# A change to a kernel

A Trainium2 kernel in raw Bass. Each change is traced through the code before it is run; then its result is given, and at the end why.

## The inputs

The reference program's inputs, by name, type and shape:

~~~text
L0_attn_x: float32 [8, 512, 128]
L0_attn_qkv_w: float32 [384, 128]
L0_attn_qkv_b: float32 [384]
L0_attn_proj_w: float32 [128, 128]
L0_attn_proj_b: float32 [128]
L0_ffn_Wqkv: float32 [6, 128, 3072]
L0_ffn_q_scale: float32 [6, 64]
L0_ffn_k_scale: float32 [6, 64]
L0_ffn_Wo: float32 [6, 1024, 128]
L0_ffn_ln_g: float32 [6, 128]
L0_ffn_ln_b: float32 [6, 128]
L0_ffn_W1: float32 [6, 128, 682]
L0_ffn_b1: float32 [6, 682]
L0_ffn_W2: float32 [6, 341, 128]
L0_ffn_b2: float32 [6, 128]
~~~

## The kernel

This version passes the check below. Parts that the changes do not touch are left out, as marked.

~~~python
import numpy as np
import concourse.bass as bass
from concourse import mybir
from contextlib import ExitStack
F32 = mybir.dt.float32
BF16 = mybir.dt.bfloat16
ALU = mybir.AluOpType
ACT = mybir.ActivationFunctionType
AX = mybir.AxisListType
D = 128
B = 8
S = 512
T = S // 128
HEADS = 16
LAYERS = 6
HD = D // HEADS
A_SCALE = 1.0 / float(np.sqrt(HD))
ROWS = 64
WD = 64
INNER = HEADS * WD
WIN = 32
HALF = 8
STEPS = 2 * T
QK_SCALE = 8.0
MASKED = -1.0e30
FF = 341
FC = [128, 128, FF - 256]
EPS = 1e-5
NVEC = 9
def flat(ap):
    return ap.rearrange("p a b -> p (a b)")
def program(nc, xT, a_wT, a_b, a_pT, a_pb, a_rope, win_rope, masks, ident_in,
            wqkv, wo, w1, w2, vecs, qk_scale, outT):
    ctx = ExitStack()
    with ctx:
        def sem(name):
            return ctx.enter_context(nc.semaphore(name))
        def sb(stack, name, shape, dt=F32):
            return stack.enter_context(nc.sbuf_tensor(name, shape, dt))
        def ps(stack, name, shape, dt=F32):
            return stack.enter_context(nc.psum_tensor(name, shape, dt))
# ... lines 42 to 44 left out
        ident = sb(ctx, "ident", [128, 128])
        ident_bf = sb(ctx, "ident_bf", [128, 128], BF16)
        mean_w = sb(ctx, "mean_w", [128, 128])
        eps_col = sb(ctx, "eps_col", [128, 1])
        mask_bf = sb(ctx, "mask_bf", [128, 128 + 2 * 256], BF16)
# ... lines 50 to 68 left out
        def alone(engine):
            engine.sem_inc(waited, 1)
# ... lines 71 to 100 left out
        def ln_finish(dve, dst, b0, v, gain=None, bias=None):
# ... lines 102 to 120 left out
        def ln_vector(dve, dst, b0, v, bank, gain=None, bias=None):
# ... lines 122 to 125 left out
        part = ExitStack()
# ... lines 127 to 136 left out
        rest = sb(part, "rest", [128, T, 2 * D])
        qk_st = sb(part, "qk_st", [128, 2, T * HEADS, ROWS], BF16)
        qkT = sb(part, "qkT", [128, 2, 2, HEADS // 2, S], BF16)
        v_a = sb(part, "v_a", [128, 2, T, HEADS, HD + 1])
        mx_a = sb(part, "mx_a", [128, 2, T, 8])
        mx_rest = sb(part, "mx_rest", [128, T, 8])
        mx_st = sb(part, "mx_st", [128, T, 2 * 3 * 4], BF16)
        mx_T = sb(part, "mx_T", [24, S], BF16)
        pT_a = sb(part, "pT_a", [128, 4, S])
        rs_a = sb(part, "rs_a", [128, T, 8])
        ao_t = sb(part, "ao_t", [128, T, D])
        ao_a = sb(part, "ao_a", [128, S])
        s1_psum = ps(part, "s1_psum", [128, 2, S])
        s2_psum = ps(part, "s2_psum", [128, 2, S])
        o_psum = ps(part, "o_psum", [128, 2, S])
        tr_psum = ps(part, "tr_psum", [128, 2, S], BF16)
        m_psum = ps(part, "m_psum", [128, S])
# ... lines 154 to 156 left out
        a_qkv = sem("a_qkv")
        a_v = sem("a_v")
# ... lines 159 to 162 left out
        rest_ready = sem("rest_ready")
        part2_ready = sem("part2_ready")
        parts_ready = sem("parts_ready")
        fill_done = sem("fill_done")
        fill_read = sem("fill_read")
        s1_done = sem("s1_done")
        max_done = sem("max_done")
        mx_step = sem("mx_step")
        mt_done = sem("mt_done")
        mt_read = sem("mt_read")
        mt_in = sem("mt_in")
        s2_done = sem("s2_done")
        p_ready = sem("p_ready")
        pv_a = sem("pv_a")
        rs_ready = sem("rs_ready")
        ao_ready = sem("ao_ready")
        aot_done = sem("aot_done")
        aot_read = sem("aot_read")
        a_out = sem("a_out")
        a_done = sem("a_done")
        UNITS1 = [(0, [0, 1, 2, 3])] + [(1, [0, 1]), (1, [2, 3])] + [(j, [e]) for j in (2, 3) for e in range(4)]
        UNITS2 = [(k, [e]) for k in (0, 1) for e in range(4)] + [(2, [0, 1]), (2, [2, 3])] + [(3, [0, 1, 2, 3])]
        NQ = len(UNITS1)
        NU = 4 * NQ
        def unit(units, p):
            quad = p // NQ
            return (quad // 2, quad % 2) + units[p % NQ]
        Q_PARTS = (slice(0, 3), slice(4, 6), slice(3, 4))
        K_PARTS = (slice(2, 5), slice(1, 6, 4), slice(0, 1))
        MROW = 6 * HD
# ... lines 193 to 198 left out
        def places(ap):
            return ap.rearrange("p (j h) r d -> p j h r d", h=HEADS)
        def since(engine, semaphore, value):
            if not (isinstance(value, int) and value < 1):
                engine.wait_ge(semaphore, value)
        def fills_before(t):
            return 0 if isinstance(t, int) and t < -1 else 8 * t + 12
        def maxima_before(t):
            return 2 * t + 2
        def slots(engine, slot):
            slot(-2, 0, True, False, False)
            slot(-1, 1, True, True, False)
            with engine.Fori(0, B // 2 - 1) as pair:
                slot(pair * 2, 0, True, True, True)
                slot(pair * 2 + 1, 1, True, True, True)
            slot(B - 2, 0, False, True, True)
            slot(B - 1, 1, False, False, True)
        FILL_AT = (1, 3, 5, 7)
        PROJ_AT = (2, 4, 6, 8)
        MAXIMA_AT = NU // 2 + 7
        PART1_AT = 20
        with nc.Block() as block:
            @block.sync
            def _(sp):
                sp.dma_start(x1[:, :, :], xT).then_inc(x_in, 16)
                sp.dma_start(ident[:, :], ident_in).then_inc(const_in, 16)
                sp.dma_start(mask_f[:, :], masks).then_inc(const_in, 16)
                sp.dma_start(w_qkv_a[:, :], a_wT).then_inc(const_in, 16)
                sp.dma_start(bias_a[:, :], a_b.partition_broadcast(128)).then_inc(const_in, 16)
                sp.dma_start(w_proj_a[:, :], a_pT).then_inc(const_in, 16)
                sp.dma_start(bias_proj[:, :], a_pb).then_inc(const_in, 16)
                sp.dma_start(rope_a[:, :, :, :], a_rope).then_inc(const_in, 16)
                def slot(t, parity, prep, one, two):
                    if one:
                        for g in range(2):
                            sp.wait_ge(mt_read, maxima_before(t) + g + 1)
                            for par in range(2):
                                r = 64 * par + MROW
                                sp.dma_start(qkT[r:r + 3, 1 - parity, 0, 4 * g:4 * g + 4, :],
                                             mx_T[12 * par:12 * par + 12, :]).then_inc(mt_in, 16)
                slots(sp, slot)
            @block.gpsimd
            def _(pool):
                pool.memset(mean_w[:, :], 1.0 / D).then_inc(const_ready, 1)
                pool.memset(eps_col[:, :], EPS).then_inc(const_ready, 1)
                pool.memset(v_a[:, :, :, :, :], 1.0).then_inc(const_ready, 1)
                pool.memset(qk_st[:, 0, :, :], 0.0).then_inc(const_ready, 1)
                pool.memset(qk_st[:, 1, :, :], -1.0).then_inc(const_ready, 1)
                pool.wait_ge(const_in, 7 * 16)
                pool.tensor_copy(ident_bf[:, :], ident[:, :]).then_inc(const_ready, 1)
                pool.tensor_copy(mask_bf[:, :], mask_f[:, :]).then_inc(const_ready, 1)
                pool.wait_ge(const_ready, 7)
                def slot(t, parity, prep, one, two):
                    if one:
                        pool.wait_ge(ao_ready, 2 * t + 2)
                        alone(pool)
                        pool.tensor_copy(v_a[:, 1 - parity, :, :, 0:HD],
                                         qkv_a[:, :, 2 * D:3 * D].rearrange("p j (h d) -> p j h d", d=HD)).then_inc(a_v, 1)
                    if prep:
                        s = t + 2
                        half = HD // 2
                        qk = qkv_a[:, :, 0:2 * D].rearrange("p j (h d) -> p j h d", d=HD)
                        ra = rot_a[:, :, :].rearrange("p j (h d) -> p j h d", d=HD)
                        rb = rot_b[:, :, :].rearrange("p j (h d) -> p j h d", d=HD)
                        def table(i, lo, hi):
                            return rope_a[:, :, i, lo:hi].unsqueeze(2).broadcast_to([128, T, 2 * HEADS, hi - lo])
                        pool.wait_ge(a_qkv, 4 * s + 4)
                        since(pool, parts_ready, 2 * s)
                        alone(pool)
                        pool.tensor_tensor(ra, qk, table(0, 0, HD), ALU.mult).then_inc(a_rota, 1)
                        pool.tensor_tensor(rb[:, :, :, 0:half], qk[:, :, :, half:HD], table(1, half, HD), ALU.mult).then_inc(a_rotb, 1)
                        pool.tensor_tensor(rb[:, :, :, half:HD], qk[:, :, :, 0:half], table(1, 0, half), ALU.mult).then_inc(a_rotb, 1)
                        pool.wait_ge(a_rota, s + 1)
                        pool.wait_ge(a_rotb, 2 * s + 2)
                        alone(pool)
                        pool.tensor_tensor(rot_a[:, :, :], rot_a[:, :, :], rot_b[:, :, :], ALU.add).then_inc(a_rope_done, 1)
                        pool.wait_ge(part1_ready, 2 * s + 2)
                        pool.wait_ge(a_rope_done, s + 1)
                        alone(pool)
                        for i in range(2):
                            pool.tensor_tensor(by_head(rest, i), by_head(rot_a, i),
                                               places(st_part(i, 0))[:, :, :, 0, :], ALU.subtract).then_inc(rest_ready, 1)
                        pool.wait_ge(rest_ready, 2 * s + 2)
                        alone(pool)
                        for i in range(2):
                            pool.tensor_copy(places(st_part(i, 1))[:, :, :, 0, :], by_head(rest, i)).then_inc(part2_ready, 1)
                            pool.tensor_copy(places(st_part(i, 1))[:, :, :, 1, :], by_head(rest, i)).then_inc(part2_ready, 1)
                        pool.wait_ge(part2_ready, 4 * s + 4)
                        alone(pool)
                        for i in range(2):
                            pool.tensor_tensor(places(st_part(i, 2))[:, :, :, 0, :], by_head(rest, i),
                                               places(st_part(i, 1))[:, :, :, 0, :], ALU.subtract).then_inc(parts_ready, 1)
                slots(pool, slot)
            @block.scalar
            def _(act):
# ... lines 294 to 298 left out
                act.wait_ge(ln_done, B)
                def slot(t, parity, prep, one, two):
                    fills = fills_before(t)
                    def read_fill(n, buf, g):
                        act.wait_ge(fill_done, fills + n + 1)
                        pr = 4 * g + 2 * (n % 2)
                        act.activation(qkT[:, buf, (n // 2) % 2, pr:pr + 2, :], tr_psum[:, :, :], ACT.Copy).then_inc(fill_read, 1)
                    def read_maxima(g):
                        n = maxima_before(t) + g
                        act.wait_ge(mt_done, n + 1)
                        since(act, mt_in, 32 * n)
                        act.activation(mx_T[:, :], tr_psum[0:24, 0, :], ACT.Copy).then_inc(mt_read, 1)
                    if prep:
                        since(act, a_proj, 4 * (t + 2))
                        alone(act)
                        act.activation(xa[:, :], xn[:, t + 2, :], ACT.Copy).then_inc(a_x, 1)
                    for p in range(NU):
                        if two:
                            _, _, k, es = unit(UNITS2, p)
                            w = len(es) * 128 * (T - k)
                            act.wait_ge(s2_done, t * NU + p + 1)
                            act.wait_ge(pv_a, t * NU + p + 1)
                            alone(act)
                            act.activation(pT_a[:, p % 4, 0:w], s2_psum[:, p % 2, 0:w], ACT.Exp, scale=A_SCALE).then_inc(p_ready, 1)
                        if one and p - 1 in FILL_AT:
                            read_fill(FILL_AT.index(p - 1), 1 - parity, 1)
                        if one and p == MAXIMA_AT + 1:
                            read_maxima(0)
                        if prep and p == PART1_AT:
                            act.wait_ge(a_rope_done, t + 3)
                            alone(act)
                            for i in range(2):
                                for r in range(3):
                                    ins = act.activation(places(st_part(i, 0))[:, :, :, r, :], by_head(rot_a, i), ACT.Copy)
                                ins.then_inc(part1_ready, 1)
                    if prep:
                        for n in range(3):
                            read_fill(4 * one + n, parity, 0)
                    if one:
                        read_maxima(1)
                    if two:
                        act.wait_ge(aot_done, t + 1)
                        act.activation(ao_a[:, :], m_psum[:, :], ACT.Copy).then_inc(aot_read, 1)
                    if prep:
                        read_fill(4 * one + 3, parity, 0)
                slots(act, slot)
                act.wait_ge(a_done, B + 1)
                with act.Fori(0, B // 2) as pair:
                    b0 = pair * 2
                    ln_scalar(act, x1, b0, b0 + B, ln_bank)
            @block.tensor
            def _(pe):
# ... lines 351 to 354 left out
                    ln_tensor(pe, b0, ln_bank)
                pe.wait_ge(ln_done, B)
                def slot(t, parity, prep, one, two):
                    fills, maxima = fills_before(t), maxima_before(t)
                    def rows(par):
                        return slice(ROWS * par, ROWS * par + ROWS)
                    def row_scores(p):
                        g, par, j, es = unit(UNITS1, p)
                        w = 128 * (j + 1)
                        if p in (0, 2 * NQ):
                            since(pe, fill_read, fills if p == 0 else fills + 4)
                        since(pe, max_done, (t + 1) * NU + p - 1)
                        alone(pe)
                        for i, e in enumerate(es):
                            nc.tensor.matmul(s1_psum[:, p % 2, w * i:w * i + w],
                                             qkT[rows(par), 1 - parity, 0, 4 * g + e, 128 * j:128 * j + 128],
                                             qkT[rows(par), 1 - parity, 1, 4 * g + e, 0:w], start=i == 0, stop=False)
                        for i, e in enumerate(es):
                            ins = nc.tensor.matmul(s1_psum[:, p % 2, w * i + w - 128:w * i + w], ident_bf[:, :],
                                                   mask_bf[:, 0:128], start=False, stop=e == es[-1])
                        ins.then_inc(s1_done, 1)
                    def column_scores(p):
                        g, par, k, es = unit(UNITS2, p)
                        w = 128 * (T - k)
                        if p in (0, 2 * NQ):
                            pe.wait_ge(mt_in, 32 * (2 * t + g + 1))
                        pe.wait_ge(p_ready, t * NU + p + 1)
                        alone(pe)
                        for i, e in enumerate(es):
                            nc.tensor.matmul(s2_psum[:, p % 2, w * i:w * i + w],
                                             qkT[rows(par), parity, 1, 4 * g + e, 128 * k:128 * k + 128],
                                             qkT[rows(par), parity, 0, 4 * g + e, 128 * k:S], start=i == 0, stop=False)
                        for i, e in enumerate(es):
                            ins = nc.tensor.matmul(s2_psum[:, p % 2, w * i:w * i + 128], mask_bf[:, 0:128],
                                                   ident_bf[:, :], start=False, stop=e == es[-1])
                        ins.then_inc(s2_done, 1)
                    def values(p):
                        g, par, k, es = unit(UNITS2, p)
                        w = 128 * (T - k)
                        if p == 0:
                            pe.wait_ge(a_v, t + 1)
                        if p in (0, 2 * NQ):
                            pe.wait_ge(ao_ready, 2 * t + g + 1)
                        pe.wait_ge(p_ready, t * NU + p + 3)
                        alone(pe)
                        for i, e in enumerate(es):
                            h = 2 * e + par
                            first, last = p % (2 * NQ) == 0, p % (2 * NQ) == 2 * NQ - 1 and e == es[-1]
                            for j in range(k, T):
                                at = w * i + 128 * (j - k)
                                c = (j * 8 + h) * (HD + 1)
                                ins = nc.tensor.matmul(o_psum[:, g, c:c + HD + 1], pT_a[:, p % 4, at:at + 128],
                                                       v_a[:, parity, k, 8 * g + h, :],
                                                       start=first and j == k, stop=last and j == T - 1)
                        ins.then_inc(pv_a, 1)
                    def bank_free(n_fills, n_maxima):
                        since(pe, fill_read, fills + n_fills)
                        since(pe, mt_read, maxima + n_maxima)
                    def fill(n, g, before, n_maxima):
                        bank_free(before + n, n_maxima)
                        alone(pe)
                        pr = 4 * g + 2 * (n % 2)
                        for c in range(2):
                            for j in range(T):
                                at = HEADS * j + 2 * (pr + c)
                                ins = nc.tensor.transpose(tr_psum[:, c, 128 * j:128 * j + 128],
                                                          qk_st[:, n // 2, at:at + 2, :], ident_bf[:, :])
                        ins.then_inc(fill_done, 1)
                    def transpose_maxima(g, before):
                        bank_free(before, g)
                        pe.wait_ge(mx_step, 5 * (maxima + g + 1))
                        alone(pe)
                        for j in range(T):
                            ins = nc.tensor.transpose(tr_psum[0:24, 0, 128 * j:128 * j + 128], mx_st[:, j, :], ident_bf[:, :])
                        ins.then_inc(mt_done, 1)
                    def project(j):
                        if j == 0:
                            pe.wait_ge(a_x, t + 3)
                            since(pe, a_done, t + 1)
                        else:
                            pe.wait_ge(a_qkv, 4 * (t + 2) + j)
                        alone(pe)
                        nc.tensor.matmul(m_psum[:, 0:3 * D], xa[:, 128 * j:128 * j + 128], w_qkv_a[:, :],
                                         start=True, stop=True).then_inc(a_proj, 1)
                    early = 4 * one
                    for p in range(NU):
                        if one:
                            row_scores(p)
                        if two:
                            column_scores(p)
                            if p >= 2:
                                values(p - 2)
                        if one and p in FILL_AT:
                            fill(FILL_AT.index(p), 1, 0, 0)
                        if prep and p in PROJ_AT:
                            project(PROJ_AT.index(p))
                        if one and p == MAXIMA_AT:
                            transpose_maxima(0, 4)
                    if prep:
                        pe.wait_ge(parts_ready, 2 * (t + 3))
                        fill(0, 0, early, one)
                    if two:
                        values(NU - 2)
                    if prep:
                        fill(1, 0, early, one)
                    if two:
                        values(NU - 1)
                    if prep:
                        fill(2, 0, early, one)
                    if one:
                        transpose_maxima(1, early + 3 * prep)
                    if two:
                        pe.wait_ge(ao_ready, 2 * t + 4)
                        if prep:
                            pe.wait_ge(a_qkv, 4 * (t + 3))
                        else:
                            pe.wait_ge(a_done, t + 1)
                        alone(pe)
                        for j in range(T):
                            ins = nc.tensor.transpose(m_psum[:, 128 * j:128 * j + 128], ao_t[:, j, :], ident[:, :])
                        ins.then_inc(aot_done, 1)
                    if prep:
                        fill(3, 0, early, 2 * one)
                    if two:
                        pe.wait_ge(aot_read, t + 1)
                        alone(pe)
                        nc.tensor.matmul(m_psum[:, :], w_proj_a[:, :], ao_a[:, :], start=True, stop=True).then_inc(a_out, 1)
                slots(pe, slot)
                pe.wait_ge(a_done, B + 1)
                with pe.Fori(0, B // 2) as pair:
                    b0 = pair * 2
                    ln_tensor(pe, b0 + B, ln_bank)
            @block.vector
            def _(dve):
# ... lines 489 to 492 left out
                    b0 = pair * 2
                    ln_vector(dve, xn, b0, b0, ln_bank)
                dve.sem_inc(a_done, 1)
                dve.sem_inc(ao_ready, 2)
                dve.sem_inc(p_ready, 2)
                dve.sem_inc(pv_a, 4)
                def slot(t, parity, prep, one, two):
                    def maximum(p):
                        g, par, j, es = unit(UNITS1, p)
                        n, w = len(es), 128 * (j + 1)
                        dve.wait_ge(s1_done, (t + 1) * NU + p + 1)
                        alone(dve)
                        at = 4 * par + es[0]
                        dve.tensor_reduce(mx_a[:, g, j, at:at + n], s1_psum[:, p % 2, 0:n * w].rearrange("p (e w) -> p e w", w=w),
                                          AX.X, ALU.max).then_inc(max_done, 1)
                    def split_maxima(g, step):
                        n = maxima_before(t) + g
                        m = mx_a[:, g, :, :].rearrange("p j (a e) -> p j a e", e=4)
                        rest4 = mx_rest[:, :, :].rearrange("p j (a e) -> p j a e", e=4)
                        parts = mx_st[:, :, :].rearrange("p j (a c e) -> p j a c e", a=2, c=3)
                        if step == 0:
                            since(dve, mt_done, n)
                            dve.wait_ge(max_done, (t + 1) * NU + 2 * NQ * (g + 1))
                        else:
                            dve.wait_ge(mx_step, 5 * n + step)
                        alone(dve)
                        if step % 2 == 0:
                            src = m if step == 0 else rest4
                            ins = dve.tensor_copy(parts[:, :, :, step // 2, :], src)
                        else:
                            src = m if step == 1 else rest4
                            ins = dve.tensor_tensor(rest4, src, parts[:, :, :, step // 2, :], ALU.subtract)
                        ins.then_inc(mx_step, 1)
                    def normalise(g):
                        dve.wait_ge(pv_a, t * NU + 2 * NQ * (g + 1) + 4)
                        dve.wait_ge(ao_ready, 2 * t + g + 2)
                        alone(dve)
                        o = o_psum[:, g, 0:T * 8 * (HD + 1)].rearrange("p (j h d) -> p j h d", j=T, h=8)
                        dve.reciprocal(rs_a[:, :, :], o[:, :, :, HD]).then_inc(rs_ready, 1)
                        dve.wait_ge(rs_ready, 2 * t + g + 1)
                        alone(dve)
                        dve.tensor_tensor(ao_t[:, :, 64 * g:64 * g + 64].rearrange("p j (h d) -> p j h d", d=HD),
                                          o[:, :, :, 0:HD], rs_a[:, :, :].unsqueeze(3).broadcast_to([128, T, 8, HD]),
                                          ALU.mult).then_inc(ao_ready, 1)
                    since(dve, mx_step, 5 * maxima_before(t))
                    for p in range(NU):
                        if two and p == 2 * NQ + 2:
                            normalise(0)
                        if one:
                            maximum(p)
                            if 0 <= p - 2 * NQ < 5:
                                split_maxima(0, p - 2 * NQ)
                        if prep and p - 1 in PROJ_AT:
# ... lines 546 to 549 left out
                            alone(dve)
                            dve.tensor_tensor(qkv_a[:, j, :], m_psum[:, 0:3 * D], bias_a[:, :], ALU.add).then_inc(a_qkv, 1)
                    if one:
                        for step in range(5):
                            split_maxima(1, step)
                    if two:
                        normalise(1)
                        dve.wait_ge(a_out, t + 1)
                        alone(dve)
                        dve.scalar_tensor_tensor(x1[:, t, :], m_psum[:, :], bias_proj[:, :], x1[:, t, :],
                                                 ALU.add, ALU.add).then_inc(a_done, 1)
                slots(dve, slot)
                with dve.Fori(0, B // 2) as pair:
# ... lines 563 to 565 left out
        part = ExitStack()
# ... lines 567 to 588 left out
        pr = sb(part, "pr", [128, 2, HALF, WD])
# ... lines 590 to 641 left out
        ATT_IN = 3 * 16
        FFN_IN = 3 * 16
        HW = HALF * WD
# ... lines 645 to 647 left out
        HEAD, BODY, TAIL = range(3)
        LAG = 3
# ... lines 650 to 814 left out
                def scores(base, i):
                    j, g = i // 2, i % 2
                    pe.wait_ge(t_read, 2 * (base + i) + 2)
                    first = 128 + (0 if j == 0 else 256)
                    for par in range(2):
                        nc.tensor.matmul(s_psum[:, par, 0:256], ident_bf[:, :], mask_bf[:, first:first + 256],
                                         start=True, stop=False)
                    for par in range(2):
                        r = slice(64 * par, 64 * par + 64)
                        for c in range(4):
                            for w in range(4):
                                ins = nc.tensor.matmul(s_psum[32 * w:32 * w + 32, par, 64 * c:64 * c + 64],
                                                       qT[r, i % 2, c, 32 * w:32 * w + 32],
                                                       kT[r, 4 * g + c, 128 * j + 32 * w:128 * j + 32 * w + 64],
                                                       start=False, stop=c == 3)
                    ins.then_inc(s_done, 1)
# ... lines 831 to 836 left out
                def values(base, i, par):
                    n = base + i
                    pe.wait_ge(pt_read, n + 1)
                    pe.wait_ge(proj_read, 4 * n + 6)
                    alone(pe)
                    r = slice(64 * par, 64 * par + 64)
                    for c in range(4):
                        for w in range(4):
                            ins = nc.tensor.matmul(ov_psum[32 * w:32 * w + 32, par, 64 * c:64 * c + 64],
                                                   pT[r, i % 2, 128 * c + 32 * w:128 * c + 32 * w + 32],
                                                   v_t[r, i % 4, w, 64 * c:64 * c + 64], start=True, stop=True)
                    if par:
                        ins.then_inc(pv_done, 1)
# ... lines 850 to 1047 left out
    scale = base[None, :] ** ((t - f(S // 2)) / f(WIN // 2))[:, None]
    c, s = np.cos(ang), np.sin(ang)
    rows = []
# ... lines 1051 to 1054 left out
def mask_tables():
# ... lines 1056 to 1059 left out
    first = ok & ~((q[:, None] < WIN) & (k < WIN))
    w = [np.tile(np.where(m, 0.0, MASKED), (1, 4)) for m in (first, ok)]
    return np.concatenate([causal] + w, 1).astype(np.float32)
def kernel(**inputs):
# ... lines 1064 to 1086 left out
    for name, v in arrays.items():
        feed[name] = np.ascontiguousarray(v)
        args.append(nc.dram_tensor("in_" + name, feed[name].shape, mybir.dt.from_np(feed[name].dtype), kind="ExternalInput").ap())
    out = nc.dram_tensor("out_t", (D, B, S), F32, kind="ExternalOutput").ap()
# ... lines 1091 to 1094 left out
~~~

## The check

Each version is built for the chip and then run in the instruction-level simulator with its race detector on. The run must end, and the outputs must be finite and agree with the reference within bounds. A version can fail by a data race, a semaphore race, a deadlock, NaN or inf, wrong values, a read of memory that it has not written, or a refusal by the build. The simulator fills memory that was never written with NaN and refuses most reads of bytes that still belong to an earlier tile. The race detector takes semaphore waits and drains, with what follows from them, as order. Queue order serves between TensorE's matmuls and transposes, except in the row-tile case below; on another engine it does not order a compute instruction's write after an earlier compute instruction's read, whatever the distance. It also counts as data races, when nothing orders them, two engines on one PSUM bank and 32-partition quadrant, reads included; two matmuls from different row tiles of one tiling mode into one bank and quadrant; and two Pool instructions in which different Q7 cores both read or both write the same 16 partitions, the cores being counted from each operand's start partition. A wait on an engine's compute instruction covers its earlier compute instructions. Most reads of SBUF or PSUM bytes last written under another tensor's name are refused, padding included.

## Change 1, to the kernel above

~~~diff
--- before.py
+++ after.py
@@ -137,13 +137,14 @@
         rest = sb(part, "rest", [128, T, 2 * D])
         qk_st = sb(part, "qk_st", [128, 2, T * HEADS, ROWS], BF16)
         qkT = sb(part, "qkT", [128, 2, 2, HEADS // 2, S], BF16)
-        v_a = sb(part, "v_a", [128, 2, T, HEADS, HD + 1])
+        v_a = sb(part, "v_a", [128, 2, T, HEADS, 32])
         mx_a = sb(part, "mx_a", [128, 2, T, 8])
         mx_rest = sb(part, "mx_rest", [128, T, 8])
         mx_st = sb(part, "mx_st", [128, T, 2 * 3 * 4], BF16)
         mx_T = sb(part, "mx_T", [24, S], BF16)
-        pT_a = sb(part, "pT_a", [128, 4, S])
-        rs_a = sb(part, "rs_a", [128, T, 8])
+        pT_a = [sb(part, f"pT_a{k}", [128, 4, S - 128 * k]) for k in range(T)]
+        o_a = sb(part, "o_a", [128, 2, S])
+        rs_a = sb(part, "rs_a", [128, T, 4])
         ao_t = sb(part, "ao_t", [128, T, D])
         ao_a = sb(part, "ao_a", [128, S])
         s1_psum = ps(part, "s1_psum", [128, 2, S])
@@ -163,17 +164,17 @@
         rest_ready = sem("rest_ready")
         part2_ready = sem("part2_ready")
         parts_ready = sem("parts_ready")
-        fill_done = sem("fill_done")
-        fill_read = sem("fill_read")
+        tr_done = sem("tr_done")
+        tr_read = sem("tr_read")
         s1_done = sem("s1_done")
         max_done = sem("max_done")
         mx_step = sem("mx_step")
-        mt_done = sem("mt_done")
-        mt_read = sem("mt_read")
         mt_in = sem("mt_in")
         s2_done = sem("s2_done")
         p_ready = sem("p_ready")
         pv_a = sem("pv_a")
+        o_read = sem("o_read")
+        ot_a = sem("ot_a")
         rs_ready = sem("rs_ready")
         ao_ready = sem("ao_ready")
         aot_done = sem("aot_done")
@@ -184,9 +185,10 @@
         UNITS2 = [(k, [e]) for k in (0, 1) for e in range(4)] + [(2, [0, 1]), (2, [2, 3])] + [(3, [0, 1, 2, 3])]
         NQ = len(UNITS1)
         NU = 4 * NQ
+        LAST = {3: 0, 7: 1, 9: 2, 10: 3}
         def unit(units, p):
             quad = p // NQ
-            return (quad // 2, quad % 2) + units[p % NQ]
+            return (quad // 2, (quad + (units is UNITS2)) % 2) + units[p % NQ]
         Q_PARTS = (slice(0, 3), slice(4, 6), slice(3, 4))
         K_PARTS = (slice(2, 5), slice(1, 6, 4), slice(0, 1))
         MROW = 6 * HD
@@ -202,9 +204,7 @@
             if not (isinstance(value, int) and value < 1):
                 engine.wait_ge(semaphore, value)
         def fills_before(t):
-            return 0 if isinstance(t, int) and t < -1 else 8 * t + 12
-        def maxima_before(t):
-            return 2 * t + 2
+            return 0 if isinstance(t, int) and t < -1 else 10 * t + 14
         def slots(engine, slot):
             slot(-2, 0, True, False, False)
             slot(-1, 1, True, True, False)
@@ -231,7 +231,7 @@
                 def slot(t, parity, prep, one, two):
                     if one:
                         for g in range(2):
-                            sp.wait_ge(mt_read, maxima_before(t) + g + 1)
+                            sp.wait_ge(tr_read, fills_before(t) + (5, 9 if prep else 6)[g])
                             for par in range(2):
                                 r = 64 * par + MROW
                                 sp.dma_start(qkT[r:r + 3, 1 - parity, 0, 4 * g:4 * g + 4, :],
@@ -250,7 +250,7 @@
                 pool.wait_ge(const_ready, 7)
                 def slot(t, parity, prep, one, two):
                     if one:
-                        pool.wait_ge(ao_ready, 2 * t + 2)
+                        pool.wait_ge(ao_ready, 4 * t + 4)
                         alone(pool)
                         pool.tensor_copy(v_a[:, 1 - parity, :, :, 0:HD],
                                          qkv_a[:, :, 2 * D:3 * D].rearrange("p j (h d) -> p j h d", d=HD)).then_inc(a_v, 1)
@@ -299,15 +299,20 @@
                 act.wait_ge(ln_done, B)
                 def slot(t, parity, prep, one, two):
                     fills = fills_before(t)
-                    def read_fill(n, buf, g):
-                        act.wait_ge(fill_done, fills + n + 1)
+                    late = 5 * one
+                    def read_fill(at, n, buf, g):
+                        act.wait_ge(tr_done, fills + at + 1)
                         pr = 4 * g + 2 * (n % 2)
-                        act.activation(qkT[:, buf, (n // 2) % 2, pr:pr + 2, :], tr_psum[:, :, :], ACT.Copy).then_inc(fill_read, 1)
+                        act.activation(qkT[:, buf, n // 2, pr:pr + 2, :], tr_psum[:, :, :], ACT.Copy).then_inc(tr_read, 1)
                     def read_maxima(g):
-                        n = maxima_before(t) + g
-                        act.wait_ge(mt_done, n + 1)
-                        since(act, mt_in, 32 * n)
-                        act.activation(mx_T[:, :], tr_psum[0:24, 0, :], ACT.Copy).then_inc(mt_read, 1)
+                        act.wait_ge(tr_done, fills + (5, 9 if prep else 6)[g])
+                        since(act, mt_in, 32 * (2 * t + 2 + g))
+                        act.activation(mx_T[:, :], tr_psum[0:24, 0, :], ACT.Copy).then_inc(tr_read, 1)
+                    def read_output(quad):
+                        act.wait_ge(pv_a, 16 * t + 4 * quad + 8)
+                        act.wait_ge(ot_a, 4 * t + quad + 1)
+                        alone(act)
+                        act.activation(o_a[:, quad % 2, :], o_psum[:, quad % 2, :], ACT.Copy).then_inc(o_read, 1)
                     if prep:
                         since(act, a_proj, 4 * (t + 2))
                         alone(act)
@@ -315,13 +320,17 @@
                     for p in range(NU):
                         if two:
                             _, _, k, es = unit(UNITS2, p)
-                            w = len(es) * 128 * (T - k)
+                            n, w, quad = len(es), 128 * (T - k), p // NQ
+                            if quad and p % NQ == 2:
+                                read_output(quad - 1)
                             act.wait_ge(s2_done, t * NU + p + 1)
-                            act.wait_ge(pv_a, t * NU + p + 1)
+                            act.wait_ge(pv_a, 16 * t + 4 * quad + k + 1)
                             alone(act)
-                            act.activation(pT_a[:, p % 4, 0:w], s2_psum[:, p % 2, 0:w], ACT.Exp, scale=A_SCALE).then_inc(p_ready, 1)
+                            act.activation(flat(pT_a[k][:, es[0]:es[0] + n, :]), s2_psum[:, p % 2, 0:n * w], ACT.Exp,
+                                           scale=A_SCALE).then_inc(p_ready, 1)
                         if one and p - 1 in FILL_AT:
-                            read_fill(FILL_AT.index(p - 1), 1 - parity, 1)
+                            n = FILL_AT.index(p - 1)
+                            read_fill(n, n, 1 - parity, 1)
                         if one and p == MAXIMA_AT + 1:
                             read_maxima(0)
                         if prep and p == PART1_AT:
@@ -333,14 +342,16 @@
                                 ins.then_inc(part1_ready, 1)
                     if prep:
                         for n in range(3):
-                            read_fill(4 * one + n, parity, 0)
+                            read_fill(late + n, n, parity, 0)
                     if one:
                         read_maxima(1)
                     if two:
+                        read_output(3)
+                    if prep:
+                        read_fill(late + 3 + one, 3, parity, 0)
+                    if two:
                         act.wait_ge(aot_done, t + 1)
                         act.activation(ao_a[:, :], m_psum[:, :], ACT.Copy).then_inc(aot_read, 1)
-                    if prep:
-                        read_fill(4 * one + 3, parity, 0)
                 slots(act, slot)
                 act.wait_ge(a_done, B + 1)
                 with act.Fori(0, B // 2) as pair:
@@ -355,78 +366,87 @@
                     ln_tensor(pe, b0, ln_bank)
                 pe.wait_ge(ln_done, B)
                 def slot(t, parity, prep, one, two):
-                    fills, maxima = fills_before(t), maxima_before(t)
+                    fills, late = fills_before(t), 5 * one
                     def rows(par):
                         return slice(ROWS * par, ROWS * par + ROWS)
-                    def row_scores(p):
-                        g, par, j, es = unit(UNITS1, p)
-                        w = 128 * (j + 1)
-                        if p in (0, 2 * NQ):
-                            since(pe, fill_read, fills if p == 0 else fills + 4)
-                        since(pe, max_done, (t + 1) * NU + p - 1)
+                    def scores(p):
+                        if one:
+                            g1, par1, j, es1 = unit(UNITS1, p)
+                            w1 = 128 * (j + 1)
+                            if p % (2 * NQ) == 0:
+                                since(pe, tr_read, fills + 4 * g1)
+                            since(pe, max_done, t * NU + (NU + p - 1))
+                        if two:
+                            g2, par2, k, es2 = unit(UNITS2, p)
+                            w2 = 128 * (T - k)
+                            if p % (2 * NQ) == 0:
+                                pe.wait_ge(mt_in, 32 * (2 * t + g2 + 1))
+                            pe.wait_ge(p_ready, t * NU + p + 1)
                         alone(pe)
-                        for i, e in enumerate(es):
-                            nc.tensor.matmul(s1_psum[:, p % 2, w * i:w * i + w],
-                                             qkT[rows(par), 1 - parity, 0, 4 * g + e, 128 * j:128 * j + 128],
-                                             qkT[rows(par), 1 - parity, 1, 4 * g + e, 0:w], start=i == 0, stop=False)
-                        for i, e in enumerate(es):
-                            ins = nc.tensor.matmul(s1_psum[:, p % 2, w * i + w - 128:w * i + w], ident_bf[:, :],
-                                                   mask_bf[:, 0:128], start=False, stop=e == es[-1])
-                        ins.then_inc(s1_done, 1)
-                    def column_scores(p):
-                        g, par, k, es = unit(UNITS2, p)
-                        w = 128 * (T - k)
-                        if p in (0, 2 * NQ):
-                            pe.wait_ge(mt_in, 32 * (2 * t + g + 1))
-                        pe.wait_ge(p_ready, t * NU + p + 1)
+                        if one:
+                            q, k_ = (qkT[rows(par1), 1 - parity, i, :, :] for i in range(2))
+                            for i, e in enumerate(es1):
+                                nc.tensor.matmul(s1_psum[:, p % 2, w1 * i:w1 * i + w1], q[:, 4 * g1 + e, 128 * j:128 * j + 128],
+                                                 k_[:, 4 * g1 + e, 0:w1], start=i == 0, stop=False)
+                        if two:
+                            q, k_ = (qkT[rows(par2), parity, i, :, :] for i in range(2))
+                            for i, e in enumerate(es2):
+                                nc.tensor.matmul(s2_psum[:, p % 2, w2 * i:w2 * i + w2], k_[:, 4 * g2 + e, 128 * k:128 * k + 128],
+                                                 q[:, 4 * g2 + e, 128 * k:S], start=i == 0, stop=False)
+                        if one:
+                            for i, e in enumerate(es1):
+                                ins = nc.tensor.matmul(s1_psum[:, p % 2, w1 * i + w1 - 128:w1 * i + w1], ident_bf[:, :],
+                                                       mask_bf[:, 0:128], start=False, stop=e == es1[-1])
+                            ins.then_inc(s1_done, 1)
+                        if two:
+                            for i, e in enumerate(es2):
+                                ins = nc.tensor.matmul(s2_psum[:, p % 2, w2 * i:w2 * i + 128], mask_bf[:, 0:128],
+                                                       ident_bf[:, :], start=False, stop=e == es2[-1])
+                            ins.then_inc(s2_done, 1)
+                    def values(last):
+                        quad, k = last // NQ, LAST[last % NQ]
+                        g, par = quad // 2, (quad + 1) % 2
+                        if quad == 0 and k == 0:
+                            pe.wait_ge(a_v, t + 1)
+                        if k == 0:
+                            pe.wait_ge(o_read, 4 * t + quad + 1)
+                        pe.wait_ge(p_ready, t * NU + last + 3)
                         alone(pe)
-                        for i, e in enumerate(es):
-                            nc.tensor.matmul(s2_psum[:, p % 2, w * i:w * i + w],
-                                             qkT[rows(par), parity, 1, 4 * g + e, 128 * k:128 * k + 128],
-                                             qkT[rows(par), parity, 0, 4 * g + e, 128 * k:S], start=i == 0, stop=False)
-                        for i, e in enumerate(es):
-                            ins = nc.tensor.matmul(s2_psum[:, p % 2, w * i:w * i + 128], mask_bf[:, 0:128],
-                                                   ident_bf[:, :], start=False, stop=e == es[-1])
-                        ins.then_inc(s2_done, 1)
-                    def values(p):
-                        g, par, k, es = unit(UNITS2, p)
-                        w = 128 * (T - k)
-                        if p == 0:
-                            pe.wait_ge(a_v, t + 1)
-                        if p in (0, 2 * NQ):
-                            pe.wait_ge(ao_ready, 2 * t + g + 1)
-                        pe.wait_ge(p_ready, t * NU + p + 3)
+                        for e in range(4):
+                            ins = nc.tensor.matmul(o_psum[32 * e:32 * e + 32, quad % 2, 128 * k:S],
+                                                   v_a[:, parity, k, 8 * g + 2 * e + par, :], pT_a[k][:, e, :],
+                                                   start=k == 0, stop=k == T - 1)
+                        ins.then_inc(pv_a, 1)
+                    def output(quad):
+                        pe.wait_ge(o_read, 4 * t + quad + 3)
+                        if quad == 0 and prep:
+                            pe.wait_ge(a_qkv, 4 * (t + 3))
+                        elif quad == 0:
+                            pe.wait_ge(a_done, t + 1)
+                        else:
+                            pe.wait_ge(ao_ready, 4 * t + quad + 4)
                         alone(pe)
-                        for i, e in enumerate(es):
-                            h = 2 * e + par
-                            first, last = p % (2 * NQ) == 0, p % (2 * NQ) == 2 * NQ - 1 and e == es[-1]
-                            for j in range(k, T):
-                                at = w * i + 128 * (j - k)
-                                c = (j * 8 + h) * (HD + 1)
-                                ins = nc.tensor.matmul(o_psum[:, g, c:c + HD + 1], pT_a[:, p % 4, at:at + 128],
-                                                       v_a[:, parity, k, 8 * g + h, :],
-                                                       start=first and j == k, stop=last and j == T - 1)
-                        ins.then_inc(pv_a, 1)
-                    def bank_free(n_fills, n_maxima):
-                        since(pe, fill_read, fills + n_fills)
-                        since(pe, mt_read, maxima + n_maxima)
-                    def fill(n, g, before, n_maxima):
-                        bank_free(before + n, n_maxima)
+                        for j in range(T):
+                            ins = nc.tensor.transpose(m_psum[:, 128 * j:128 * j + 128], o_a[:, quad % 2, 128 * j:128 * j + 128],
+                                                      ident[:, :])
+                        ins.then_inc(ot_a, 1)
+                    def fill(at, n, g):
+                        since(pe, tr_read, fills + at)
                         alone(pe)
                         pr = 4 * g + 2 * (n % 2)
                         for c in range(2):
                             for j in range(T):
-                                at = HEADS * j + 2 * (pr + c)
+                                r = HEADS * j + 2 * (pr + c)
                                 ins = nc.tensor.transpose(tr_psum[:, c, 128 * j:128 * j + 128],
-                                                          qk_st[:, n // 2, at:at + 2, :], ident_bf[:, :])
-                        ins.then_inc(fill_done, 1)
-                    def transpose_maxima(g, before):
-                        bank_free(before, g)
-                        pe.wait_ge(mx_step, 5 * (maxima + g + 1))
+                                                          qk_st[:, n // 2, r:r + 2, :], ident_bf[:, :])
+                        ins.then_inc(tr_done, 1)
+                    def transpose_maxima(g):
+                        since(pe, tr_read, fills + (4, 8 if prep else 5)[g])
+                        pe.wait_ge(mx_step, 5 * (2 * t + g + 3))
                         alone(pe)
                         for j in range(T):
                             ins = nc.tensor.transpose(tr_psum[0:24, 0, 128 * j:128 * j + 128], mx_st[:, j, :], ident_bf[:, :])
-                        ins.then_inc(mt_done, 1)
+                        ins.then_inc(tr_done, 1)
                     def project(j):
                         if j == 0:
                             pe.wait_ge(a_x, t + 3)
@@ -436,46 +456,42 @@
                         alone(pe)
                         nc.tensor.matmul(m_psum[:, 0:3 * D], xa[:, 128 * j:128 * j + 128], w_qkv_a[:, :],
                                          start=True, stop=True).then_inc(a_proj, 1)
-                    early = 4 * one
                     for p in range(NU):
-                        if one:
-                            row_scores(p)
-                        if two:
-                            column_scores(p)
-                            if p >= 2:
-                                values(p - 2)
+                        if one or two:
+                            scores(p)
+                        if two and p >= 2 and (p - 2) % NQ in LAST:
+                            values(p - 2)
+                        if two and p >= NQ and p % NQ == 4:
+                            output(p // NQ - 1)
                         if one and p in FILL_AT:
-                            fill(FILL_AT.index(p), 1, 0, 0)
+                            fill(FILL_AT.index(p), FILL_AT.index(p), 1)
                         if prep and p in PROJ_AT:
                             project(PROJ_AT.index(p))
                         if one and p == MAXIMA_AT:
-                            transpose_maxima(0, 4)
+                            transpose_maxima(0)
                     if prep:
                         pe.wait_ge(parts_ready, 2 * (t + 3))
-                        fill(0, 0, early, one)
+                        fill(late + 0, 0, 0)
                     if two:
                         values(NU - 2)
                     if prep:
-                        fill(1, 0, early, one)
+                        fill(late + 1, 1, 0)
                     if two:
                         values(NU - 1)
                     if prep:
-                        fill(2, 0, early, one)
+                        fill(late + 2, 2, 0)
                     if one:
-                        transpose_maxima(1, early + 3 * prep)
+                        transpose_maxima(1)
                     if two:
-                        pe.wait_ge(ao_ready, 2 * t + 4)
-                        if prep:
-                            pe.wait_ge(a_qkv, 4 * (t + 3))
-                        else:
-                            pe.wait_ge(a_done, t + 1)
+                        output(3)
+                    if prep:
+                        fill(late + 3 + one, 3, 0)
+                    if two:
+                        pe.wait_ge(ao_ready, 4 * t + 8)
                         alone(pe)
                         for j in range(T):
                             ins = nc.tensor.transpose(m_psum[:, 128 * j:128 * j + 128], ao_t[:, j, :], ident[:, :])
                         ins.then_inc(aot_done, 1)
-                    if prep:
-                        fill(3, 0, early, 2 * one)
-                    if two:
                         pe.wait_ge(aot_read, t + 1)
                         alone(pe)
                         nc.tensor.matmul(m_psum[:, :], w_proj_a[:, :], ao_a[:, :], start=True, stop=True).then_inc(a_out, 1)
@@ -493,25 +509,27 @@
                     b0 = pair * 2
                     ln_vector(dve, xn, b0, b0, ln_bank)
                 dve.sem_inc(a_done, 1)
-                dve.sem_inc(ao_ready, 2)
+                dve.sem_inc(ao_ready, 4)
+                dve.sem_inc(o_read, 2)
+                dve.sem_inc(ot_a, 2)
                 dve.sem_inc(p_ready, 2)
                 dve.sem_inc(pv_a, 4)
                 def slot(t, parity, prep, one, two):
                     def maximum(p):
                         g, par, j, es = unit(UNITS1, p)
                         n, w = len(es), 128 * (j + 1)
-                        dve.wait_ge(s1_done, (t + 1) * NU + p + 1)
+                        dve.wait_ge(s1_done, t * NU + (NU + p + 1))
                         alone(dve)
                         at = 4 * par + es[0]
                         dve.tensor_reduce(mx_a[:, g, j, at:at + n], s1_psum[:, p % 2, 0:n * w].rearrange("p (e w) -> p e w", w=w),
                                           AX.X, ALU.max).then_inc(max_done, 1)
                     def split_maxima(g, step):
-                        n = maxima_before(t) + g
+                        n = 2 * t + 2 + g
                         m = mx_a[:, g, :, :].rearrange("p j (a e) -> p j a e", e=4)
                         rest4 = mx_rest[:, :, :].rearrange("p j (a e) -> p j a e", e=4)
                         parts = mx_st[:, :, :].rearrange("p j (a c e) -> p j a c e", a=2, c=3)
                         if step == 0:
-                            since(dve, mt_done, n)
+                            since(dve, tr_done, fills_before(t) + (-1, 5)[g])
                             dve.wait_ge(max_done, (t + 1) * NU + 2 * NQ * (g + 1))
                         else:
                             dve.wait_ge(mx_step, 5 * n + step)
@@ -523,21 +541,22 @@
                             src = m if step == 1 else rest4
                             ins = dve.tensor_tensor(rest4, src, parts[:, :, :, step // 2, :], ALU.subtract)
                         ins.then_inc(mx_step, 1)
-                    def normalise(g):
-                        dve.wait_ge(pv_a, t * NU + 2 * NQ * (g + 1) + 4)
-                        dve.wait_ge(ao_ready, 2 * t + g + 2)
+                    def normalise(quad):
+                        g, par = quad // 2, (quad + 1) % 2
+                        dve.wait_ge(ot_a, 4 * t + quad + 3)
+                        dve.wait_ge(ao_ready, 4 * t + quad + 4)
                         alone(dve)
-                        o = o_psum[:, g, 0:T * 8 * (HD + 1)].rearrange("p (j h d) -> p j h d", j=T, h=8)
+                        o = m_psum[:, :].rearrange("p (j e d) -> p j e d", j=T, e=4)
                         dve.reciprocal(rs_a[:, :, :], o[:, :, :, HD]).then_inc(rs_ready, 1)
-                        dve.wait_ge(rs_ready, 2 * t + g + 1)
+                        dve.wait_ge(rs_ready, 4 * t + quad + 1)
                         alone(dve)
-                        dve.tensor_tensor(ao_t[:, :, 64 * g:64 * g + 64].rearrange("p j (h d) -> p j h d", d=HD),
-                                          o[:, :, :, 0:HD], rs_a[:, :, :].unsqueeze(3).broadcast_to([128, T, 8, HD]),
+                        dst = ao_t[:, :, 64 * g:64 * g + 64].rearrange("p j (e a d) -> p j e a d", a=2, d=HD)[:, :, :, par, :]
+                        dve.tensor_tensor(dst, o[:, :, :, 0:HD], rs_a[:, :, :].unsqueeze(3).broadcast_to([128, T, 4, HD]),
                                           ALU.mult).then_inc(ao_ready, 1)
-                    since(dve, mx_step, 5 * maxima_before(t))
+                    since(dve, mx_step, 5 * (2 * t + 2))
                     for p in range(NU):
-                        if two and p == 2 * NQ + 2:
-                            normalise(0)
+                        if two and p >= NQ and p % NQ == 5:
+                            normalise(p // NQ - 1)
                         if one:
                             maximum(p)
                             if 0 <= p - 2 * NQ < 5:
@@ -553,7 +572,7 @@
                         for step in range(5):
                             split_maxima(1, step)
                     if two:
-                        normalise(1)
+                        normalise(3)
                         dve.wait_ge(a_out, t + 1)
                         alone(dve)
                         dve.scalar_tensor_tensor(x1[:, t, :], m_psum[:, :], bias_proj[:, :], x1[:, t, :],
~~~

### Trace

1. Hunks in order.
- Allocation: `v_a` last dim 9→32. `pT_a` becomes four tensors `[128, 4, S - 128 * k]`. `o_a` is new, `rs_a` shrinks to `[128, T, 4]`.
- Semaphores: fill and maxima pairs merge into `tr_done`/`tr_read`; `o_read` and `ot_a` are new.
- `unit` flips the parity for `UNITS2`; `LAST` is new; `fills_before` becomes `10 * t + 14`.
- SP and Pool: new wait values on `tr_read` and `ao_ready`.
- ACT: renumbered fills, `read_output`, Exp into `pT_a[k]`.
- PE: merged `scores`, column-tiled `values`, `output` through `m_psum`, moved last fill.
- DVE: initial increments, `normalise(quad)` from `m_psum`, new `split_maxima` wait.

2. Space and names. `v_a` goes from 4608 to 16384 bytes per partition, `pT_a` from 8192 to 4*4*(512+384+256+128) = 20480, and `o_a` adds 4096: about 28 KiB of growth. The visible tensors (qkT 32768, qk_st 16384 and the rest) stay far from 208 KiB, though the total cannot be formed. PSUM is unchanged. Four semaphores go and four come.

3. Do the merged transpose counts agree? Slot -2 makes four fills: 0 to 4. Slot -1 starts at 10*(-1)+14 = 4 and makes 4 early fills, one maxima, 3 fills, one maxima, one fill: 10, ending at 14 = `fills_before(0)`. Slot 6 starts at 74 and makes 4+1+1 = 6; slot 7 makes none.
- PE positions: early `at` 0..3, maxima 0 waits +4, late fills 5,6,7, maxima 1 waits +8 (or +5 without prep), last fill `late + 3 + one` = 9. In slot -2 it is 3.
- ACT waits +1..+4, +5, +6..+8, +9 (or +6), +10, in that order on its own queue. SP waits +5 and +9 or +6, exactly the maxima reads. The numbering closes.

4. Is `mx_st` overwritten before its transpose? `fills_before(t) + (-1, 5)[g]`: for g=1, the fifth transpose of this slot is maxima 0. For g=0, the previous maxima 1 was ninth of ten, hence minus 1. At t=6 the preceding slot 5 has prep, so it holds. `mx_T` waits `32 * (2 * t + 2 + g)`, all earlier DMA pairs. Closed.

5. Merged `scores`. Both waits precede both groups. s1 needs maxima through p-2: `t * NU + (NU + p - 1)`. s2 needs exps through p-2: initial 2, so `t * NU + p + 1`. Could two row tiles meet in one bank? Within a trip `par1` and `par2` differ, but they write s1 and s2, separate banks. At a quad change, p and p-2 share a bank with different rows, and the max_done or p_ready wait separates them. Each bank has one `start` on its first matmul; the later slices overwrite as their bits are clear, as the Trainium skill's PSUM page states, and the masks accumulate. The mask increments come last in their groups.

6. Parity pairing. `UNITS2` quads give (g,par) = (0,1),(0,0),(1,1),(1,0). `values` and `normalise` use `(quad + 1) % 2`, which matches; g still changes at p=22, where `mt_in` is awaited.

7. Exp targets. Unit (k,es) has n*w columns: k=2 pairs give 2*256, k=3 gives 4*128, k=1 gives 384. `flat(pT_a[k][:, es0:es0+n, :])` has the same n*(512-128k). The overwrite needs the previous quad's `values` for k: initial 4 + 16t + 4(quad-1) + k+1 = `16 * t + 4 * quad + k + 1`. Closed.

8. `values`. `LAST` {3:0, 7:1, 9:2, 10:3} marks each k's last unit; p_ready `last + 3` is initial 2 plus last+1 exps. Output is M=32 at partitions 32e, N = 512-128k, one bank. `start=k == 0` clears bank × quadrant e over all 512 columns, and k=1..3 add onto columns 128k:S. The four e are different quadrants, K=128, so one row tile. Rows 8..31 of each quadrant come from `v_a` columns that the Pool memset fills with ones, so they hold row sums, finite; `a_v` covers that memset.

9. Bank reuse of `o_psum`: `o_read >= 4t+quad+1`, initial 2, means reads through quad-2, the same bank. ACT reads quad-1 at p%11 = 2 after pv_a `16t + 4(quad-1) + 8`, all four of that quad; those are issued by p = 11q+1, while PE then fills the other bank. No collision.

10. `o_a` reuse: ACT waits `ot_a >= 4t + quad + 1`, initial 2, so outputs through quad-2. PE `output` waits `o_read >= 4t+quad+3`, this very read. Both hold for t=0 quad 0 (1 and 3) and quad 3 (4 and 6).

11. `m_psum` users. Projects sit at p=2..8, and their adds end at `a_qkv = 4(t+3)`, awaited by `output(0)` at p=15; without prep it awaits a_done t+1. Outputs 1..3 await `ao_ready 4t+quad+4`, i.e. normalise(quad-1). The `ao_t` transpose awaits 4t+8, then aot_read, then a_out, then a_done gates the next slot. The four unseen DVE lines before the projection add stay unguessed.

12. Does any engine stall another? At p = 11q+4 PE needs maxima through p-2 and o_read(q-1), which ACT performs before exp 11q+2, itself fed by PE scores 11q+2. DVE's normalise at p%11=5 needs output from p%11=4, issued before. Tail: PE runs fills 0,1,2 with values between, maxima 1, output(3), fill 3, transposes; ACT reads fills 0..2, maxima 1, output 3, fill 3, then `ao_a`. The orders match; the first tail fill waits only on Pool's `parts_ready`. No cycle.

13. Initial increments: could ACT's `o_read` mix with DVE's 2? ACT's first one waits pv_a>=8, which needs DVE's last initial increment, after `o_read` in its queue; PE's `ot_a` follows `o_read>=3`. Ordered.

14. `normalise` shapes. After the transpose, column 128j+32e+d holds head e, dim d; column d=8 is the sum. Destination is `(e a d)` at a=par, head 2e+par. Three free dims on each operand, as `parts` already has on this engine, with one PSUM input. `rs_ready` 4t+quad+1 and `ao_ready` order the `rs_a` uses. `ao_t` overwrite follows PE's `ot_a`, later than the old transposes.

15. Pool's `ao_ready 4t+4` means all of slot t-1 normalised, hence its `values` finished before `v_a[1 - parity]` is rewritten.

16. Weighing: every count resolves and no fault was found. The riskiest new access is the column-tiled fp32 write into `o_psum`, closed by `pe.wait_ge(o_read, 4 * t + quad + 1)` and the per-quadrant `start`. What the builder does with 32-column fp32 tiles the Trainium skill does not say beyond the placement rule. The forecast is that it passes.

Verdict before the run: it passes the check (chance of passing: 82 in 100).

### Result

The version passed the check.

## Why change 1 passed

A near version deadlocked:

~~~text
DeadlockException: Deadlock detected!
simulate(): machine quiescent with 5 timeline(s) still parked — deadlock:
  Core 0: ACT waits for PE, PE waits for ACT.
  The program has branches, so an instruction said to be still to come may never run.
  Core 0: ACT is stuck at I-1383 (EventSemaphore, just before kernel.py:310): tr_done (Sem124) is 79 and must be >= 83. PE I-4370 (Matmult, kernel.py:448) would add 1, but comes 4 instructions after I-4366, where PE is stuck.
  Core 0: PE is stuck at I-4366 (EventSemaphore, just before kernel.py:448): tr_read (Sem125) is 79 and must be >= 82. ACT I-1384 (Activation, kernel.py:310) would add 1, but comes 1 instruction after I-1383, where ACT is stuck.
[cut]
~~~

From that version to this one:

~~~diff
--- before.py
+++ after.py
@@ -232,5 +232,5 @@
                     if one:
                         for g in range(2):
-                            sp.wait_ge(tr_read, fills_before(t) + (5, 9)[g])
+                            sp.wait_ge(tr_read, fills_before(t) + (5, 9 if prep else 6)[g])
                             for par in range(2):
                                 r = 64 * par + MROW
@@ -306,5 +306,5 @@
                         act.activation(qkT[:, buf, n // 2, pr:pr + 2, :], tr_psum[:, :, :], ACT.Copy).then_inc(tr_read, 1)
                     def read_maxima(g):
-                        act.wait_ge(tr_done, fills + (5, 9)[g])
+                        act.wait_ge(tr_done, fills + (5, 9 if prep else 6)[g])
                         since(act, mt_in, 32 * (2 * t + 2 + g))
                         act.activation(mx_T[:, :], tr_psum[0:24, 0, :], ACT.Copy).then_inc(tr_read, 1)
@@ -442,5 +442,5 @@
                         ins.then_inc(tr_done, 1)
                     def transpose_maxima(g):
-                        since(pe, tr_read, fills + (4, 8)[g])
+                        since(pe, tr_read, fills + (4, 8 if prep else 5)[g])
                         pe.wait_ge(mx_step, 5 * (2 * t + g + 3))
                         alone(pe)
~~~

The easiest place to break was the shared transpose count in the one slot that has `one` but not `prep`, t = 6. There `fills_before(6)` is 74. Four early fills and maxima 0 bring `tr_done` and `tr_read` to 79. With no late fills, maxima 1 is the sixth transpose. The passing lines use `8 if prep else 5` on PE, so it waits for `tr_read` 79, already reached. They use `9 if prep else 6` on ACT and SP, so both wait for 80.

The near version had plain `(4, 8)[g]` and `(5, 9)[g]`. PE then waited for 82 and ACT for 83, counting three late fills that this slot never issues. The message shows exactly that: `tr_done` is 79 and must be >= 83, `tr_read` is 79 and must be >= 82, ACT and PE parked on each other. SP's old target would be 83 too; the printed part of the message names no SP pair. In slots with both `one` and `prep` all ten transposes occur, so the constants were right there; slot -2, with `prep` alone, does not use them.

The deciding rule is from the code and the message: a wait must not exceed the increments that can precede it. The other new chain, `o_psum` to `o_a` to `m_psum` to `normalise`, is held by `o_read`, `ot_a` and `ao_ready`, whose targets recount correctly with the initial increments.

The trace in hindsight. The forecast was right. Step 3 decided it: it counted six transposes from 74 in slot 6 and checked +5 on PE and +6 on ACT and SP, the values that the near version lacked.

Step 12 has one false statement, "the first tail fill waits only on Pool's `parts_ready`". `fill` also runs `since(pe, tr_read, fills + at)`, which is fills + 5 when `one` holds; `read_maxima(0)` at p = 30 supplies it, so no cycle follows.

Step 11 left the unprinted DVE lines before the projection add open, and step 16 the builder's handling of 32-column fp32 tiles. The pass settles both for the build and simulator; a chip was not run.

To carry over. When separate counters are merged into one running semaphore, recount each wait target in every slot variant, the slot that skips optional producers above all, and check that producer and consumer use the same branch.
